# A change to a kernel

A Trainium2 kernel in raw Bass. Each change is traced through the code before it is run; then its result is given, and at the end why.

## The inputs

From the reference program:

~~~python
kernel_name = 'mk_flamingo_gated_d2_seqx_r8_7cd373'
~~~

The reference program's inputs, by name, type and shape:

~~~text
x: float32 [4, 256, 256]
ctx_512: float32 [4, 256, 64]
g_xattn: float32 [2]
g_ffn: float32 [2]
L0_xattn_q_norm_w: float32 [256]
L0_xattn_k_norm_w: float32 [64]
L0_xattn_w_out: float32 [256, 256]
L0_ffn_w1: float32 [1024, 256]
L0_ffn_b1: float32 [1024]
L0_ffn_w2: float32 [256, 1024]
L0_ffn_b2: float32 [256]
L1_xattn_Wq: float32 [2048, 256]
L1_xattn_w_kc_q: float32 [16, 128, 192]
L1_xattn_w_kc_kv: float32 [16, 128, 64]
L1_xattn_W_qr: float32 [16, 192, 64]
L1_xattn_W_kr: float32 [16, 64, 64]
L1_xattn_Wo: float32 [256, 2048]
L1_ffn_router_w: float32 [64, 256]
L1_ffn_gate_up_proj: float32 [64, 128, 256]
L1_ffn_down_proj: float32 [64, 256, 64]
L1_ffn_shared_gate_w: float32 [64, 256]
L1_ffn_shared_up_w: float32 [64, 256]
L1_ffn_shared_down_w: float32 [256, 64]
L1_ffn_shared_expert_gate_w: float32 [1, 256]
~~~

## The kernel

This version passes the check below. Parts that the changes do not touch are left out, as marked.

~~~python
from contextlib import ExitStack
import numpy as np
import concourse.bass as bass
from concourse import mybir
ALU = mybir.AluOpType
ACT = mybir.ActivationFunctionType
AX = mybir.AxisListType
F32 = mybir.dt.float32
F32R = mybir.dt.float32r
BF16 = mybir.dt.bfloat16
P = 128
SEQS, T, D = 4, 256, 256
TILES = SEQS * T // P
TOK = SEQS * T
DC = 64
KD = D // P
# ... lines 17 to 20 left out
QH, HD = 16, 16
GROUPS = 4
CHUNKS = QH * HD // P
HPC = QH // CHUNKS
PAIRS = QH // 2
DIAG = P + HD
HID = 1024
HK = HID // P
# ... lines 29 to 35 stand in the diff
TB = 2
BLK = TOK // TB
PARAMS = (("g", 4), ("qw", D), ("kw", DC), ("b1", HID), ("b2", D))
CONSTS = (("ident", P), ("causal", P), ("headmask", HPC), ("expertsel", E),
          ("cos0", 2 * HD), ("sin0", 2 * HD), ("cosk", 2 * DC), ("sink", 2 * DC),
          ("cosq", FCH * T), ("sinq", FCH * T))
def offsets(table):
    at, out = 0, {}
    for name, w in table:
# ... lines 45 to 47 left out
def shape_constants():
# ... lines 49 to 52 left out
        at, w = tabs[name]
# ... lines 54 to 59 left out
    t = np.arange(T, dtype=f32)
# ... lines 61 to 65 left out
    def signed(s):
        h = s.shape[-1] // 2
        return np.concatenate([-s[:, :h], s[:, h:]], -1)
    a0 = np.concatenate([angles(HD)] * 2, -1)
    put("cos0", by_tile(np.cos(a0)))
    put("sin0", by_tile(signed(np.sin(a0))))
    ak = np.repeat(angles(DC), 2, -1)
    put("cosk", by_tile(np.cos(ak)))
    put("sink", by_tile(signed(np.sin(ak))))
    aq = np.repeat(angles(LQ), 2, -1)
    cos, sin = np.cos(aq), np.sin(aq)
    cross = np.concatenate([sin[:, LQ // 2:], -sin[:, :LQ // 2]], -1)
    for name, a in (("cosq", cos), ("sinq", cross)):
        put(name, pair_order(np.stack([a.T, a.T])).transpose(1, 0, 2))
    return c
def pair_order(a):
    half = LQ // 2
    lo, hi = (a[:, n * half:(n + 1) * half].reshape((LQ,) + a.shape[2:]) for n in range(2))
# ... lines 84 to 86 left out
        self.eng, self.sem, self.per_round = eng, sem, per_round
# ... lines 88 to 97 left out
def flamingo_program(nc, x, ctx, consts, params, woutT, w1T, w2T, wq, wkcq, wqr, wkr, wkckv, woT,
# ... lines 99 to 101 left out
    with ExitStack() as stack:
        room = [stack]
        def sb(name, shape, dt=F32):
            return room[0].enter_context(nc.sbuf_tensor(name, shape, dt))
        def sem(name):
            return stack.enter_context(nc.semaphore(name))
        pair_bank = [stack.enter_context(nc.psum_tensor(f"pair_bank{i}", [P, 2, 512], F32)) for i in range(4)]
        bank = [pair_bank[i // 2][:, i % 2, :] for i in range(8)]
# ... lines 110 to 122 left out
        def const(name):
            at, w = tabs[name]
            return c_sb[:, at:at + w]
# ... lines 126 to 132 left out
        wqrT_sb = sb("wqrT_sb", [P, FCH * P])
        wkrT_sb = sb("wkrT_sb", [P, P])
        wkckv_sb = sb("wkckv_sb", [P, 2, DC])
        woT_sb = sb("woT_sb", [P, 2, D])
        w_mean = sb("w_mean", [P, 2])
        room[0] = ExitStack()
        kvtmp = sb("kvtmp", [P, TILES, DC])
        kn = sb("kn", [P, TILES, DC])
        kr = sb("kr", [P, TILES, DC])
        ktmp = sb("ktmp", [P, TILES, DC])
# ... lines 143 to 151 left out
        qT = [sb(f"qT{c}", [P, T]) for c in range(CHUNKS)]
        kT = [sb(f"kT{c}", [P, T]) for c in range(CHUNKS)]
        kpad = [sb(f"kpad{c}", [P, HPC, T]) for c in range(CHUNKS)]
# ... lines 155 to 160 left out
        oT = [sb(f"oT{c}", [P, T]) for c in range(CHUNKS)]
        wout_sb = sb("wout_sb", [P, KD, D])
        w1_raw = sb("w1_raw", [P, KD * HID])
        w2_raw = sb("w2_raw", [P, HK * D])
        w1q = sb("w1q", [P, KD, HID], BF16)
        w2q = sb("w2q", [P, HK, D], BF16)
# ... lines 167 to 173 left out
        aq = sb("aq", [P, TILES, D], BF16)
# ... lines 175 to 185 left out
        yb = [sb(f"yb{k}", [P, D]) for k in range(2)]
# ... lines 187 to 190 left out
        router_sb = sb("router_sb", [P, KD, E])
        wsg_sb = sb("wsg_sb", [P, KD, P])
        zeros_bf = sb("zeros_bf", [P, BLK], BF16)
        e_raw = [sb(f"e_raw{k}", [P, EW]) for k in range(2)]
        room[0] = ExitStack()
# ... lines 196 to 201 stand in the diff
        kv_both_hi = sb("kv_both_hi", [P, TILES, P], F32R)
        kv_both_lo = sb("kv_both_lo", [P, TILES, P], F32R)
        keys_hi = sb("keys_hi", [P, SEQS, 2, T], F32R)
        keys_lo = sb("keys_lo", [P, SEQS, 2, T], F32R)
        q_hi = sb("q_hi", [P, TOK], F32R)
        q_lo = sb("q_lo", [P, TOK], F32R)
        lprobs = [sb(f"lprobs{k}", [P, 2, T]) for k in range(4)]
        pT_hi = [sb(f"pT_hi{k}", [P, 2, 2, T], F32R) for k in range(2)]
        pT_lo = [sb(f"pT_lo{k}", [P, 2, 2, T], F32R) for k in range(2)]
# ... lines 211 to 213 left out
        ctxT = sb("ctxT", [P, HP * TOK])
        mout = sb("mout", [P, HP * D])
# ... lines 216 to 231 left out
        silu = [sb(f"silu{k}", [P, BLK]) for k in range(2)]
        sgate = [sb(f"sgate{k}", [P, BLK]) for k in range(2)]
        act_u = sb("act_u", [P, BLK])
        act_w = [sb(f"act_w{k}", [P, BLK]) for k in range(2)]
        act_hi = [sb(f"act_hi{k}", [P, BLK], F32R) for k in range(2)]
        act_lo = [sb(f"act_lo{k}", [P, BLK], F32R) for k in range(2)]
# ... lines 238 to 248 left out
        wq_in, wkcq_in, wqr_in = sem("wq_in"), sem("wkcq_in"), sem("wqr_in")
        wkr_in, wkckv_in, woT_in = sem("wkr_in"), sem("wkckv_in"), sem("woT_in")
        kv_own, kv_ready, kv_split = sem("kv_own"), sem("kv_ready"), sem("kv_split")
        keysT_ready, keys_hi_ready, keys_lo_ready, keys_zero = (
            sem("keysT_ready"), sem("keys_hi_ready"), sem("keys_lo_ready"), sem("keys_zero"))
        c_var, c_root, dve_c, xn_ready = sem("c_var"), sem("c_root"), sem("dve_c"), sem("xn_ready")
        hT_ready, hT_hi_ready, hT_lo_ready = sem("hT_ready"), sem("hT_hi_ready"), sem("hT_lo_ready")
        gq_ready, gq_sb = sem("gq_ready"), sem("gq_sb")
# ... lines 257 to 263 stand in the diff
        lpv_done, ctxT_sb, dve_l = sem("lpv_done"), sem("ctxT_sb"), sem("dve_l")
        x3_ready, x3_done = sem("x3_ready"), sem("x3_done")
        b_stats, c_stats = sem("b_stats"), sem("c_stats")
        w1_in, w2_in = sem("w1_in"), sem("w2_in")
# ... lines 268 to 313 left out
        def _(sp):
# ... lines 315 to 321 left out
            def latent_weights(hp, first):
                def load(dst, src, arrived, used, count):
# ... lines 324 to 326 left out
                    sp.dma_start(dst[:].rearrange("p a b -> p (a b)") if len(dst.shape) == 3 else dst[:], a).then_inc(arrived, 16)
# ... lines 328 to 337 left out
            if STOP >= 4:
# ... lines 339 to 350 left out
                for b in range(SEQS):
                    sp.wait_ge(x4_done, b + 1)
                    rows = out[b * T:(b + 1) * T, :].rearrange("(i p) d -> p i d", p=P)
                    sp.dma_start(rows, x_sb[:, 2 * b:2 * b + 2, :]).then_inc(stored, 16)
# ... lines 355 to 364 left out
        def attention_a_pool(g):
# ... lines 366 to 373 left out
            def repeat_keys(b):
# ... lines 375 to 379 left out
                for i in range(2):
                    src = kr[:, bass.ds(2 * b + i, 1), :].rearrange("p o (g d) -> p (o g) d", d=HD)
                    last = nc.gpsimd.tensor_copy(
                        krep[:, i], src.unsqueeze(2).broadcast_to([P, GROUPS, QH // GROUPS, HD]))
                last.then_inc(krep_ready, 1)
            def pads(b, c, first):
# ... lines 386 to 388 left out
                nc.gpsimd.tensor_tensor(
                    kpad[c][:], kT[c][:].unsqueeze(1).broadcast_to([P, HPC, T]),
                    const("headmask").unsqueeze(2).broadcast_to([P, HPC, T]), ALU.mult).then_inc(kpad_ready, 1)
# ... lines 392 to 395 left out
                for kt in range(2):
                    src = ctx_sb[:, bass.ds(2 * b + kt, 1), 2 * c * HD:2 * (c + 1) * HD]
                    src = src.rearrange("p o (g d) -> p (o g) d", d=HD).unsqueeze(2).broadcast_to([P, 2, 4, HD])
                    dst = vflat[c][kt].rearrange("p (g n) e -> p g n e", g=2)[:, :, :, 0:HD]
                    last = nc.gpsimd.tensor_copy(dst, src)
                last.then_inc(vpad_ready, 1)
            def ternary_weights():
                g.wait_ge(w_scale_ready, 1)
                own = OwnSteps(g, pool_w, 4)
                for n, (w, q) in enumerate(((w1_raw, w1q), (w2_raw, w2q))):
                    own(nc.gpsimd.tensor_scalar(w[:], w[:], w_scale[:, n:n + 1], ROUND, ALU.mult, ALU.add))
                    own(nc.gpsimd.tensor_scalar(w[:], w[:], ROUND + 1, ROUND - 1, ALU.min, ALU.max))
                    nc.gpsimd.tensor_scalar(q[:].rearrange("p k n -> p (k n)"), w[:], -ROUND, 1.0,
                                            ALU.add, ALU.mult).then_inc(wq_ready, 1)
# ... lines 410 to 414 left out
            with g.Fori(0, SEQS - 1) as b:
# ... lines 416 to 418 left out
        def latent_kv_pool(g):
            own = OwnSteps(g, kv_own, 4)
            half = DC // 2
            cos = const("cosk").rearrange("p (i d) -> p i d", d=DC).unsqueeze(1).broadcast_to([P, SEQS, 2, DC])
            sin = const("sink").rearrange("p (i d) -> p i d", d=DC)
# ... lines 424 to 426 left out
            for lo, other in ((0, half), (half, 0)):
                own(nc.gpsimd.tensor_tensor(t4[:, :, :, lo:lo + half], c4[:, :, :, other:other + half],
                                            sin[:, :, lo:lo + half].unsqueeze(1).broadcast_to([P, SEQS, 2, half]), ALU.mult))
            own(nc.gpsimd.tensor_tensor(kv4, c4, cos, ALU.mult))
            own(nc.gpsimd.tensor_tensor(kv4, kv4, t4, ALU.add))
            own.done()
            nc.gpsimd.tensor_copy(kv_both[:, :, 1, :], kv_both[:, :, 0, :]).then_inc(kv_ready, 1)
        def latent_pool(g):
            def low_gq(p):
# ... lines 436 to 445 stand in the diff
                rows = (slice(DC, P), slice(0, DC))[j]
                nc.gpsimd.memset(keys[rows, :, j, :].bitcast(F32), 0.0).then_inc(keys_zero, 1)
                g.wait_ge(keys_zero, n + 1)
            kv = kv_both[:].rearrange("p i j d -> p i (j d)")
# ... lines 450 to 455 left out
            with g.Fori(1, HP) as p:
# ... lines 457 to 459 left out
        def experts_pool(g):
# ... lines 461 to 474 left out
            with g.Fori(0, EP // 2 - 1) as i:
# ... lines 476 to 485 left out
        def mlp_pool(g):
            def quantise(t, k):
# ... lines 488 to 490 left out
                nc.gpsimd.tensor_tensor(hq[k][:], hrnd[k][:], round_col[:].broadcast_to([P, HID]),
# ... lines 492 to 494 left out
            with g.Fori(1, SEQS) as b:
# ... lines 496 to 506 left out
        def attention_a_act(act):
            def evacuate_qk(b, c, first):
                act.wait_ge(qkT_ready, CHUNKS * b + c + 1)
                if not first:
                    act.wait_ge(scores_ready, PAIRS * (b - 1) + 4 * (c + 1))
                    act.wait_ge(kpad_ready, CHUNKS * (b - 1) + c + 1)
                nc.scalar.copy(qT[c][:], bank[6][:, 0:T])
                nc.scalar.copy(kT[c][:], bank[6][:, T:2 * T]).then_inc(qkT_sb, 1)
# ... lines 515 to 523 left out
            def evacuate_pT(b, s, early):
# ... lines 525 to 527 left out
                nc.scalar.copy(probsT[s % 2][1][:], bank[5][:, 0:3 * P]).then_inc(pT_sb_act, 1)
            def evacuate_oT(b, c, first):
# ... lines 530 to 532 left out
                nc.scalar.copy(oT[c][:], bank[6 + c][:, 0:T]).then_inc(oT_ready, 1)
# ... lines 534 to 562 left out
        def mlp_act(act):
            act.wait_ge(b_var, 1)
            nc.scalar.activation(rstd[:], var_eps[:], ACT.Sqrt).then_inc(b_root, 1)
            for n in range(2):
                act.wait_ge(aT_ready, n + 1)
                src = bank[6 + n].bitcast(BF16).rearrange("p (k t) -> p k t", k=KD)
                nc.scalar.copy(aT[:, :, n * BLK:(n + 1) * BLK], src).then_inc(aT_sb, 1)
# ... lines 570 to 576 left out
            def evacuate(t, k):
# ... lines 578 to 580 left out
                nc.scalar.copy(hqT[k][:], bank[4].bitcast(BF16).rearrange("p (c t) -> p c t", c=HK)).then_inc(hqT_sb, 1)
# ... lines 582 to 593 left out
        def experts_act(act):
            def high_weights(n, k, first):
                if not first:
                    act.wait_ge(down_done, 2 * n - 2)
                nc.scalar.copy(e_hi[k][:], e_raw[k][:]).then_inc(e_hi_ready, 1)
            def select(n, k):
                src = const("expertsel")[:, bass.ds(2 * (n - 1), 2)].unsqueeze(2).broadcast_to([P, 2, EI])
                nc.scalar.copy(sel[k][:].rearrange("p (e i) -> p e i", e=2), src).then_inc(sel_ready, 1)
# ... lines 602 to 608 left out
            for n in range(KD * TB):
                act.wait_ge(hTd_ready, n + 1)
                nc.scalar.copy(hT[:, n // 2, (n % 2) * BLK:(n % 2 + 1) * BLK], bank[4 + n]).then_inc(hTd_sb, 1)
# ... lines 612 to 622 left out
            for n in range(TB):
                act.wait_ge(combT_ready, n + 1)
                nc.scalar.copy(combT[:, n * BLK:(n + 1) * BLK], bank[n]).then_inc(combT_sb, 1)
            with act.Fori(0, EP // 2 - 1) as i:
# ... lines 627 to 641 left out
            for n in range(KD * TB):
                nc.scalar.activation(hT[:, n // 2, (n % 2) * BLK:(n % 2 + 1) * BLK], bank[n], ACT.Copy,
                                     scale=tg[:, 3:4]).then_inc(acc_sb, 1)
        def latent_act(act):
            def evacuate_gq(p):
                act.wait_ge(gq_ready, p + 1)
                half = LQ // 2
                cut = P - half
                for dk in range(KD):
                    src = bank[6 + dk][:, 0:2 * LQ].rearrange("p (j s e) -> p j s e", j=2, s=2)
                    nc.scalar.copy(gq[:, dk, 0:2, 0:half], src[:, 0])
                    nc.scalar.copy(gq[:, dk, 0:2, half:P], src[:, 1, :, 0:cut])
                    last = nc.scalar.copy(gq[:, dk, 2, :].rearrange("p (s e) -> p s e", s=2), src[:, 1, :, cut:half])
                last.then_inc(gq_sb, 1)
                act.wait_ge(gq_sb, p + 1)
                nc.scalar.copy(gq_hi[:], gq[:]).then_inc(gq_hi_ready, 1)
# ... lines 658 to 666 stand in the diff
            def high_probs(hp, u, first):
                b, i = u // 2, u % 2
                act.wait_ge(lpT_ready, 2 * SEQS * hp + u + 1)
                if not (first and b < 2):
                    act.wait_ge(lpv_done, SEQS * hp + b - 1)
                nc.scalar.copy(pT_hi[b % 2][:, :, i, :], bank[2 + u % 2].rearrange("p (k t) -> p k t", k=2)
                               ).then_inc(pT_hi_ready, 1)
            def exps(hp, u, early):
# ... lines 675 to 678 left out
                for i in range(2):
                    last = nc.scalar.activation(lprobs[u % 4][:, i, :], bank[u % 2][:, i * T:(i + 1) * T], ACT.Exp,
                                                bias=lneg[u % 4][:, i:i + 1], accum_out=lsum[u % 4][:, i:i + 1])
                last.then_inc(lexp_done, 1)
            def evacuate_ctx(hp, b):
                act.wait_ge(lpv_done, SEQS * hp + b + 1)
                src = bank[4].rearrange("p (i j t) -> p i j t", i=2, j=2)
                for j in range(2):
                    rows = slice(j * DC, (j + 1) * DC)
# ... lines 688 to 711 stand in the diff
                    high_queries(hp + 1, 1)
                evacuate_ctx(hp, 3)
            evacuate_gq(0)
            for n in range(TB):
                act.wait_ge(keysT_ready, n + 1)
                for j in range(2):
                    rows = slice(j * DC, (j + 1) * DC)
# ... lines 719 to 737 stand in the diff
            if STOP >= 2:
                mlp_act(act)
            if STOP >= 3:
                latent_act(act)
            if STOP >= 4:
                experts_act(act)
        def attention_a_pe(pe):
            def transposes(b, c, first):
# ... lines 746 to 754 left out
                for i in range(2):
                    k_in = krep[:, i, 2 * c:2 * c + 2]
                    last = nc.tensor.transpose(bank[6][:, T + i * P:T + (i + 1) * P], k_in, ident)
                last.then_inc(qkT_ready, 1)
            def scores(b, s, early):
# ... lines 760 to 765 left out
                for j in range(2):
                    dst = pair_bank[s % 2][:, j]
                    nc.tensor.matmul(dst[:, 0:3 * P], ident_bf[:], mask[:], start=True, stop=False)
                    nc.tensor.matmul(dst[:, 0:P], qT[c][:, 0:P], kpad[c][:, h + j, 0:P], start=False, stop=False)
                    last = nc.tensor.matmul(dst[:, P:3 * P], qT[c][:, P:2 * P], kpad[c][:, h + j, :],
                                            start=False, stop=True)
                last.then_inc(scores_ready, 1)
            def turn_probs(b, s, first):
                pe.wait_ge(probs_ready, PAIRS * b + s + 1)
                for j in range(2):
                    if not (first and s == 0):
                        pe.wait_ge((pT_sb_dve, pT_sb_act)[j], PAIRS * b + s)
                    dst, src = bank[4 + j], probs[s % 4][:, j]
                    nc.tensor.transpose(dst[:, 0:P], src[:, 0:P], ident)
                    nc.tensor.transpose(dst[:, P:2 * P], src[:, P:2 * P], ident)
                    nc.tensor.transpose(dst[:, 2 * P:3 * P], src[:, 2 * P:3 * P], ident).then_inc(pT_ready, 1)
            def values(b, s, first):
                c = s // 4
                if s % 4 == 0:
                    pe.wait_ge(vpad_ready, CHUNKS * b + c + 1)
                    if c == 1 and first:
                        pe.wait_ge(w_scale_ready, 1)
                    if c == 1 and not first:
                        pe.wait_ge(x1_done, b)
                    if c == 0:
                        pe.wait_ge(qkT_sb, CHUNKS * (b + 1))
                pe.wait_ge(pT_sb_dve, PAIRS * b + s + 1)
                pe.wait_ge(pT_sb_act, PAIRS * b + s + 1)
                for j in range(2):
                    h = 2 * (s % 4) + j
                    cols = slice(h * P, (h + 1) * P)
                    nc.tensor.matmul(bank[6 + c][:, 0:T], vpad[c][0][:, cols], probsT[s % 2][j][:, 0:T],
                                     start=(h == 0), stop=False, skip_group_check=True)
                    last = nc.tensor.matmul(bank[6 + c][:, P:T], vpad[c][1][:, cols],
                                            probsT[s % 2][j][:, T:T + P],
                                            start=False, stop=(h == HPC - 1), skip_group_check=True)
                last.then_inc(pv_done, 1)
# ... lines 803 to 838 left out
        def mlp_pe(pe):
            for n in range(2):
                pe.wait_ge(aq_ready, 1)
                dst = bank[6 + n].bitcast(BF16).rearrange("p (k t) -> p k t", k=KD)
# ... lines 843 to 881 left out
        def experts_pe(pe):
# ... lines 883 to 890 left out
            pe.wait_ge(hTd_sb, KD * TB)
# ... lines 892 to 913 left out
            def up(n, blk, ek):
# ... lines 915 to 918 left out
                for dk in range(KD):
                    last = split_product(bank[5], slice(dk * 2 * P + P, (dk + 1) * 2 * P), hT_hi[:, dk, cols], hT_lo[:, dk, cols],
                                         ek, dk == 0, dk == KD - 1)
                last.then_inc(up_ready, 1)
            def routed(n, blk, ek):
# ... lines 924 to 927 left out
                nc.tensor.matmul(bank[6], sel[ek][:], combT[:, blk * BLK:(blk + 1) * BLK], start=True,
                                 stop=True).then_inc(weight_ready, 1)
            def down(t, blk, ek, stop=False):
                pe.wait_ge(act_hi_ready, t + 1)
                pe.wait_ge(act_lo_ready, t + 1)
                for f in range(KD):
                    last = split_product(bank[2 * f + blk], slice(EW - D + f * P, EW - D + (f + 1) * P), act_hi[blk][:],
# ... lines 935 to 937 left out
            for blk in range(TB):
# ... lines 939 to 943 left out
                for k in range(KD):
                    last = nc.tensor.matmul(bank[6], wsg_sb[:, k, :], hT[:, k, blk * BLK:(blk + 1) * BLK],
# ... lines 946 to 949 left out
            for n in range(TB):
# ... lines 951 to 954 left out
            pe.wait_ge(combT_sb, TB)
            for n in range(KD * TB):
                nc.tensor.matmul(bank[n], ident_bf[:], zeros_bf[:], start=True, stop=False, skip_group_check=True)
            down(0, 0, 0)
            with pe.Fori(0, EP // 2) as i:
                for k in range(2):
                    n, ek = 2 * i + 1 + k, 1 - k
                    for blk in range(TB):
# ... lines 963 to 967 left out
            for b in range(SEQS):
                blk = b // 2
                pe.wait_ge(acc_sb, KD * TB if blk else KD * TB - 1)
                for i in range(2):
                    for f in range(KD):
                        at = (2 * b + i) * P
                        last = nc.tensor.transpose(bank[4 + b][:, i * D + f * P:i * D + (f + 1) * P], hT[:, f, at:at + P], ident)
                last.then_inc(y_turned, 1)
        def latent_pe(pe):
            def fold_queries(p, first):
# ... lines 978 to 1006 stand in the diff
                n, f = v // FCH, v % FCH
# ... lines 1008 to 1016 stand in the diff
                                                start=(dk == 0 and m == 0), stop=(dk == KD - 1 and m == 2))
                last.then_inc(lq_ready, 1)
            def reduced(p, n):
                if n == 0:
                    pe.wait_ge(mout_sb, p + 1)
                else:
                    pe.wait_ge(q_lo_ready, TB * p + 1)
                pe.wait_ge(roped, 2 * (TB * p + n + 1))
                for f in range(FCH):
                    last = nc.tensor.matmul(bank[5], qk[:, f, :], own_cos[n][:, f, :],
                                            start=(f == 0), stop=(f == FCH - 1))
                last.then_inc(qr_done, 1)
            def scores(hp, u, early):
                b = u // 2
                if u % SEQS == 0:
                    pe.wait_ge(q_lo_ready, TB * hp + u // SEQS + 1)
                if not early:
                    pe.wait_ge(lexp_done, 2 * SEQS * hp + u - 1)
                cols = slice(u * P, (u + 1) * P)
# ... lines 1036 to 1039 left out
            def turn_probs(hp, u, early):
# ... lines 1041 to 1043 left out
                for kt in range(2):
                    for j in range(2):
                        last = nc.tensor.transpose(bank[2 + u % 2][:, kt * T + j * P:kt * T + (j + 1) * P],
                                                   lprobs[u % 4][:, j, kt * P:(kt + 1) * P], ident)
                last.then_inc(lpT_ready, 1)
            def values(hp, b, first):
                pe.wait_ge(pT_lo_ready, 2 * SEQS * hp + 2 * b + 2)
                if not (first and b == 0):
                    pe.wait_ge(ctxT_sb, SEQS * hp + b)
                for kt in range(2):
                    for m, (kv, p) in enumerate(((kv_both_hi, pT_hi), (kv_both_lo, pT_hi), (kv_both_hi, pT_lo))):
# ... lines 1055 to 1080 stand in the diff
                if not last:
                    reduced(p, 1)
                values(hp, 3, False)
            pe.wait_ge(x2_done, TILES)
            fold_queries(0, True)
            pe.wait_ge(kv_ready, 1)
            for n in range(TB):
                for i in range(4):
# ... lines 1089 to 1095 stand in the diff
                for i in range(4):
# ... lines 1097 to 1116 stand in the diff
            for i in range(TILES):
                if i >= 4:
                    pe.wait_ge(x3_done, i - 3)
                for hp in range(HP):
                    last = nc.tensor.matmul(bank[i % 4][:, 0:D], ctxT[:, hp * TOK + i * P:hp * TOK + (i + 1) * P],
                                            mout[:, hp * D:(hp + 1) * D], start=(hp == 0), stop=(hp == HP - 1))
# ... lines 1123 to 1132 left out
        def attention_a_dve(dve):
# ... lines 1134 to 1143 left out
            link(nc.vector.tensor_scalar(var_eps[:], v, EPS, None, ALU.add))
            link(nc.vector.reciprocal(rstd[:], var_eps[:]))
            link(nc.vector.tensor_tensor(var_eps[:], v, rstd[:], ALU.mult))
            link(nc.vector.tensor_scalar(var_eps[:], var_eps[:], EPS, None, ALU.add))
            link(nc.vector.reciprocal(var_eps[:], var_eps[:]))
            link(nc.vector.tensor_tensor(rkr[:, 0:TILES], rstd[:], var_eps[:], ALU.mult))
            dve.wait_ge(ctx_in, 16)
            link(nc.vector.tensor_tensor(ktmp[:], ctx_sb[:], ctx_sb[:], ALU.mult))
            link(nc.vector.tensor_reduce(rk[:, 0:TILES], ktmp[:], AX.X, ALU.add))
            link(nc.vector.tensor_scalar(rk[:, 0:TILES], rk[:, 0:TILES], 1.0 / DC, EPS, ALU.mult, ALU.add))
# ... lines 1154 to 1157 left out
            nc.vector.tensor_copy(mask[:].rearrange("p (a k) -> p a k", a=3)[:, 0:3:2],
                                  const("causal").unsqueeze(1).broadcast_to([P, 2, P])).then_inc(consts_made, 1)
            dve.wait_ge(par_in, 16)
            def rope_tables(cos, sin, w, heads, scale):
                hw = HD // 2
                c3 = const("cos0").rearrange("p (i d) -> p i d", d=HD)
                s3 = const("sin0").rearrange("p (i d) -> p i d", d=HD)
                w3 = w.rearrange("p (h d) -> p h d", d=HD)
                for i in range(2):
                    nc.vector.scalar_tensor_tensor(out=cos[:, i], in0=c3[:, i].unsqueeze(1).broadcast_to([P, heads, HD]),
                                                   scalar=scale, in1=w3, op0=ALU.mult, op1=ALU.mult)
                    for lo, other in ((0, hw), (hw, 0)):
                        last = nc.vector.scalar_tensor_tensor(
                            out=sin[:, i, :, lo:lo + hw],
                            in0=s3[:, i, lo:lo + hw].unsqueeze(1).broadcast_to([P, heads, hw]),
                            scalar=scale, in1=w3[:, :, other:other + hw], op0=ALU.mult, op1=ALU.mult)
# ... lines 1174 to 1190 left out
            nc.vector.tensor_tensor(kr[:], kr[:], ktmp[:], ALU.add).then_inc(kr_ready, 1)
# ... lines 1192 to 1197 left out
            def rotate_queries(b, first):
# ... lines 1199 to 1208 left out
                nc.vector.tensor_tensor(qrot[:], qrot[:], qtmp[:], ALU.add).then_inc(qrot_ready, 1)
# ... lines 1210 to 1230 left out
            def residual(b):
                dve.wait_ge(wout_done, b + 1)
                xs = x_sb[:, bass.ds(2 * b, 2), :].rearrange("p i d -> p (i d)")
                nc.vector.scalar_tensor_tensor(out=xs, in0=bank[7][:], scalar=tg[:, 0:1], in1=xs,
                                               op0=ALU.mult, op1=ALU.add).then_inc(x1_done, 1)
# ... lines 1236 to 1265 left out
        def mlp_dve(dve):
# ... lines 1267 to 1271 left out
            nc.vector.tensor_scalar(var_eps[:], mv[:, :, 1], EPS, None, ALU.add).then_inc(b_var, 1)
# ... lines 1273 to 1288 left out
            def before_gelu(t, k):
# ... lines 1290 to 1292 left out
                nc.vector.scalar_tensor_tensor(
                    out=pre[k][:], in0=pair_bank[k][:].rearrange("p a n -> p (a n)"), scalar=adeq[:, bass.ds(t, 1)],
                    in1=param("b1"), op0=ALU.mult, op1=ALU.add).then_inc(pre_ready, 1)
            def row_scale(t, k):
# ... lines 1297 to 1301 left out
                nc.vector.tensor_scalar(hscale[k][:], hinv[k][:], 127.0, None, ALU.mult).then_inc(hscale_ready, 1)
                own_h(nc.vector.tensor_scalar(hdeq[k][:], hmax[k][:], w_mean[:, 1:2], 1.0 / 127.0, ALU.mult, ALU.mult))
            def residual(t, k):
                dve.wait_ge(y_ready, t + 1)
                nc.vector.scalar_tensor_tensor(out=yb[k][:], in0=bank[6 + k][:, 0:D], scalar=hdeq[k][:, 0:1],
                                               in1=param("b2"), op0=ALU.mult, op1=ALU.add).then_inc(yb_ready, 1)
                dve.wait_ge(yb_ready, t + 1)
                xs = x_sb[:, bass.ds(t, 1), :].rearrange("p o d -> p (o d)")
                nc.vector.scalar_tensor_tensor(out=xs, in0=yb[k][:], scalar=tg[:, 2:3], in1=xs,
                                               op0=ALU.mult, op1=ALU.add).then_inc(x2_done, 1)
# ... lines 1312 to 1325 left out
        def layer_norm(dve, own, var_ready, root_ready, normed):
# ... lines 1327 to 1329 left out
            nc.vector.tensor_scalar(var_eps[:], mv[:, :, 1], EPS, None, ALU.add).then_inc(var_ready, 1)
# ... lines 1331 to 1336 left out
        def experts_dve(dve):
# ... lines 1338 to 1340 left out
            dve.wait_ge(hTd_sb, KD * TB)
# ... lines 1342 to 1348 left out
            nc.vector.tensor_tensor(logits[:], lg, rmax[:].unsqueeze(2).broadcast_to([P, TILES, E]),
# ... lines 1350 to 1357 left out
            link(nc.vector.tensor_reduce(tsum[:], top8[:], AX.X, ALU.add))
            link(nc.vector.reciprocal(tinv[:], tsum[:]))
            link(nc.vector.scalar_tensor_tensor(out=comb[:], in0=chosen[:], scalar=0.0, in1=rexp[:],
                                                op0=ALU.is_lt, op1=ALU.mult))
            link(nc.vector.tensor_tensor(comb[:], comb[:], tinv[:].unsqueeze(2).broadcast_to([P, TILES, E]), ALU.mult))
# ... lines 1363 to 1366 left out
            def weigh(t, k, weights, ready, count):
                dve.wait_ge(silu_done, t + 1)
                dve.wait_ge(up_ready, t + 1)
                nc.vector.tensor_tensor(act_u[:], silu[k][:], bank[5], ALU.mult).then_inc(up_used, 1)
# ... lines 1371 to 1374 left out
                nc.vector.tensor_tensor(act_w[k][:], act_u[:], weights, ALU.mult).then_inc(act_ready, 1)
# ... lines 1376 to 1381 left out
            with dve.Fori(0, EP) as i:
# ... lines 1383 to 1385 left out
            for b in range(SEQS):
                dve.wait_ge(y_turned, b + 1)
                xs = x_sb[:, 2 * b:2 * b + 2, :].rearrange("p i d -> p (i d)")
                nc.vector.tensor_tensor(xs, bank[4 + b], xs, ALU.add).then_inc(x4_done, 1)
        def latent_dve(dve):
# ... lines 1391 to 1394 left out
            dve.wait_ge(keys_hi_ready, TB)
            for n in range(TB):
                for j in range(2):
                    rows = slice(j * DC, (j + 1) * DC)
                    to = (rows, slice(2 * n, 2 * n + 2), j)
                    last = nc.vector.tensor_tensor(keys_lo[to], bank[4 + n][rows].rearrange("p (b t) -> p b t", b=2),
                                                   keys_hi[to].bitcast(F32), ALU.subtract)
            last.then_inc(keys_lo_ready, 1)
            for n in range(KD * TB):
                dve.wait_ge(hT_hi_ready, n + 1)
                to = (slice(0, P), n % 2, slice(n // 2 * BLK, (n // 2 + 1) * BLK))
# ... lines 1406 to 1431 stand in the diff
                                        ALU.max, negate=True).then_inc(lneg_ready, 1)
            def normalise(hp, u):
                dve.wait_ge(lexp_done, 2 * SEQS * hp + u + 1)
                soft(nc.vector.reciprocal(linv[u % 4][:], lsum[u % 4][:]))
                for i in range(2):
                    last = nc.vector.tensor_scalar(lprobs[u % 4][:, i, :], lprobs[u % 4][:, i, :],
                                                   linv[u % 4][:, i:i + 1], None, ALU.mult)
# ... lines 1439 to 1444 left out
            def low_queries(p, n):
                dve.wait_ge(q_hi_ready, TB * p + n + 1)
                cols = slice(n * BLK, (n + 1) * BLK)
                nc.vector.tensor_tensor(q_lo[:, cols], bank[5], q_hi[:, cols].bitcast(F32),
                                        ALU.subtract).then_inc(q_lo_ready, 1)
            def pair(hp, last):
                soft.round(hp)
                n = 2 * SEQS
                for u in range(n):
# ... lines 1454 to 1466 stand in the diff
                low_probs(hp, 7)
                if not last:
                    low_queries(hp + 1, 1)
            for v in range(2 * FCH):
                turn(0, v, True)
            low_queries(0, 0)
            low_queries(0, 1)
            pair(0, False)
            with dve.Fori(1, HP - 1) as hp:
                pair(hp, False)
            pair(HP - 1, True)
            for i in range(TILES):
                dve.wait_ge(x3_ready, i + 1)
                nc.vector.scalar_tensor_tensor(out=x_sb[:, i, :], in0=bank[i % 4][:, 0:D], scalar=tg[:, 1:2],
                                               in1=x_sb[:, i, :], op0=ALU.mult, op1=ALU.add).then_inc(x3_done, 1)
# ... lines 1482 to 1492 left out
def laid_out(i):
    f = {k: np.ascontiguousarray(v) for k, v in i.items()}
    c = np.ascontiguousarray
    def rows(*vs):
        return c(np.broadcast_to(np.concatenate([v.reshape(-1) for v in vs])[None], (P, sum(v.size for v in vs))))
    wqr = f["L1_xattn_W_qr"]
    both = np.zeros((HP, 2, LQ, P), wqr.dtype)
# ... lines 1500 to 1502 left out
    wkrT = np.zeros((HP, 2, LR, 2, DC), wqr.dtype)
    for j in range(2):
        wkrT[:, j, :, j] = f["L1_xattn_W_kr"][j::2].transpose(0, 2, 1)
    gu = f["L1_ffn_gate_up_proj"].reshape(EP, 2, 2, EI, D)
    shared = np.zeros((1, 2, 2, EI, D), gu.dtype)
# ... lines 1508 to 1510 left out
    dn = f["L1_ffn_down_proj"].reshape(EP, 2, D, EI)
    sdn = np.zeros((1, 2, D, EI), dn.dtype)
    sdn[0, 0] = f["L1_ffn_shared_down_w"]
    dn = np.concatenate([sdn, dn], 0).transpose(0, 1, 3, 2).reshape(EP + 1, P, D)
    kmaj = lambda w: c(w.T.reshape(-1, P, w.shape[0]).transpose(1, 0, 2))
    return {
        "x": f["x"].reshape(TOK, D), "ctx": f["ctx_512"].reshape(TOK, DC),
        "consts": shape_constants(),
        "params": rows(f["g_xattn"], f["g_ffn"], f["L0_xattn_q_norm_w"], f["L0_xattn_k_norm_w"],
                       f["L0_ffn_b1"], f["L0_ffn_b2"]),
        "woutT": kmaj(f["L0_xattn_w_out"]), "w1T": kmaj(f["L0_ffn_w1"]), "w2T": kmaj(f["L0_ffn_w2"]),
        "wq": c(f["L1_xattn_Wq"].reshape(HP, 2, LK, D).transpose(0, 2, 1, 3).reshape(HP, LK, -1)),
        "wkcq": c(f["L1_xattn_w_kc_q"].reshape(HP, 2, LK, LQ).transpose(0, 2, 1, 3).reshape(HP, LK, -1)),
        "wqr": c(wqrT.reshape(HP, P, FCH * P)), "wkr": c(wkrT.reshape(HP, P, P)),
        "wkckv": c(f["L1_xattn_w_kc_kv"].reshape(HP, 2, LK, DC).transpose(0, 2, 1, 3).reshape(HP, LK, -1)),
# ... lines 1526 to 1541 left out
~~~

## The check

Each version is built for the chip and then run in the instruction-level simulator with its race detector on. The run must end, and the outputs must be finite and agree with the reference within bounds. A version can fail by a data race, a semaphore race, a deadlock, NaN or inf, wrong values, a read of memory that it has not written, or a refusal by the build. The simulator fills memory that was never written with NaN and refuses most reads of bytes that still belong to an earlier tile. The race detector takes semaphore waits and drains, with what follows from them, as order. Queue order serves between TensorE's matmuls and transposes, except in the row-tile case below; on another engine it does not order a compute instruction's write after an earlier compute instruction's read, whatever the distance. It also counts as data races, when nothing orders them, two engines on one PSUM bank and 32-partition quadrant, reads included; two matmuls from different row tiles of one tiling mode into one bank and quadrant; and two Pool instructions in which different Q7 cores both read or both write the same 16 partitions, the cores being counted from each operand's start partition. A wait on an engine's compute instruction covers its earlier compute instructions. Most reads of SBUF or PSUM bytes last written under another tensor's name are refused, padding included.

## Change 1, to the kernel above

~~~diff
--- before.py
+++ after.py
@@ -29,7 +29,7 @@
 LH, LK, LQ, LR = 16, 128, 192, 64
 HP = LH // 2
 FCH = 2 * LQ // P
-QUERY_UNITS = ((), (), (), (0, 1), (2,), (3, 4), (5,), ())
+QUERY_UNITS = ((), (0,), (1,), (2,), (3,), (4,), (5,), ())
 E, EI, TOPK = 64, 64, 8
 EP = E // 2
 EW = KD * 2 * P + D
@@ -196,6 +196,7 @@
         gq = sb("gq", [P, KD, FCH, P])
         gq_hi = sb("gq_hi", [P, KD, FCH, P], F32R)
         gq_lo = sb("gq_lo", [P, KD, FCH, P], F32R)
+        q_raw = [sb(f"q_raw{k}", [P, BLK]) for k in range(2)]
         own_cos = [sb(f"own_cos{n}", [P, FCH, BLK]) for n in range(TB)]
         partner_sin = [sb(f"partner_sin{n}", [P, FCH, BLK]) for n in range(TB)]
         qk = sb("qk", [P, FCH, P])
@@ -257,7 +258,8 @@
         mout_ready, mout_sb = sem("mout_ready"), sem("mout_sb")
         qk_ready, qk_sb = sem("qk_ready"), sem("qk_sb")
         gq_hi_ready, gq_lo_ready = sem("gq_hi_ready"), sem("gq_lo_ready")
-        lq_ready, lq_turned, roped = sem("lq_ready"), sem("lq_turned"), sem("roped")
+        lq_ready, q_raw_ready, cos_done, sin_done, roped = (
+            sem("lq_ready"), sem("q_raw_ready"), sem("cos_done"), sem("sin_done"), sem("roped"))
         qr_done, q_hi_ready, q_lo_ready = sem("qr_done"), sem("q_hi_ready"), sem("q_lo_ready")
         ls_ready, lneg_ready, lexp_done, lprobs_ready = sem("ls_ready"), sem("lneg_ready"), sem("lexp_done"), sem("lprobs_ready")
         lpT_ready, pT_hi_ready, pT_lo_ready = sem("lpT_ready"), sem("pT_hi_ready"), sem("pT_lo_ready")
@@ -436,10 +438,26 @@
                 g.wait_ge(gq_hi_ready, p + 1)
                 nc.gpsimd.tensor_tensor(gq_lo[:], gq[:], gq_hi[:].bitcast(F32), ALU.subtract).then_inc(gq_lo_ready, 1)
             def rope(p, n):
-                for part, after in ((slice(0, 2), 2), (slice(2, 3), 3)):
-                    g.wait_ge(lq_turned, 6 * p + 3 * n + after)
-                    nc.gpsimd.tensor_tensor(own_cos[n][:, part], own_cos[n][:, part], partner_sin[n][:, part],
-                                            ALU.add).then_inc(roped, 1)
+                steps = 4 * (TB * p + n)
+                by_seq = lambda a: a.rearrange("p (b t) -> p b t", b=2)
+                def partner(f, dst, rows, to, step):
+                    shape = [rows.stop - rows.start, 2, T]
+                    nc.gpsimd.tensor_tensor(by_seq(dst[to]), by_seq(q_raw[(FCH * n + f) % 2][rows]),
+                                            sin[rows, f].unsqueeze(1).broadcast_to(shape), ALU.mult).then_inc(sin_done, 1)
+                    g.wait_ge(sin_done, steps + step)
+                every, low, high = slice(0, P), slice(0, P // 2), slice(P // 2, P)
+                for f in range(2):
+                    g.wait_ge(q_raw_ready, 6 * p + FCH * n + f + 1)
+                    partner(f, partner_sin[n][:, 1 - f], every, every, f + 1)
+                g.wait_ge(cos_done, 6 * p + FCH * n + 2)
+                nc.gpsimd.tensor_tensor(own_cos[n][:, 0:2], own_cos[n][:, 0:2], partner_sin[n][:, 0:2],
+                                        ALU.add).then_inc(roped, 1)
+                g.wait_ge(q_raw_ready, 6 * p + FCH * n + 3)
+                partner(2, partner_sin[n][:, 2], low, high, 3)
+                partner(2, partner_sin[n][:, 2], high, low, 4)
+                g.wait_ge(cos_done, 6 * p + FCH * n + 3)
+                nc.gpsimd.tensor_tensor(own_cos[n][:, 2], own_cos[n][:, 2], partner_sin[n][:, 2], ALU.add).then_inc(roped, 1)
+            sin = const("sinq").rearrange("p (c t) -> p c t", c=FCH)
             g.wait_ge(x2_done, TILES)
             for n in range(4):
                 keys, j = (keys_hi, keys_lo)[n // 2], n % 2
@@ -658,9 +676,16 @@
             def evacuate_mout(p):
                 act.wait_ge(mout_ready, p + 1)
                 nc.scalar.copy(mout[:, bass.ds(p * D, D)], bank[5][:, 0:D]).then_inc(mout_sb, 1)
+            def evacuate_raw(p, v, first):
+                act.wait_ge(lq_ready, 6 * p + v + 1)
+                if not (first and v < 2):
+                    n, f = (v - 2) // FCH, (v - 2) % FCH
+                    act.wait_ge(cos_done, 6 * p + v - 1)
+                    act.wait_ge(sin_done, 4 * (TB * p + n) + (1, 2, 4)[f])
+                nc.scalar.copy(q_raw[v % 2][:], bank[6 + v % 2]).then_inc(q_raw_ready, 1)
             def evacuate_qk(p):
                 act.wait_ge(qk_ready, p + 1)
-                nc.scalar.copy(qk[:], bank[6][:, 0:FCH * P].rearrange("p (c d) -> p c d", c=FCH)).then_inc(qk_sb, 1)
+                nc.scalar.copy(qk[:], bank[5][:, 0:FCH * P].rearrange("p (c d) -> p c d", c=FCH)).then_inc(qk_sb, 1)
             def high_queries(p, n):
                 act.wait_ge(qr_done, TB * p + n + 1)
                 nc.scalar.copy(q_hi[:, n * BLK:(n + 1) * BLK], bank[5]).then_inc(q_hi_ready, 1)
@@ -688,24 +713,28 @@
                     dst = ctxT[rows, bass.ds(hp * TOK + b * T, T)].rearrange("p (i t) -> p i t", i=2)
                     last = nc.scalar.copy(dst, src[rows, :, j, :])
                 last.then_inc(ctxT_sb, 1)
-            def pair(hp, first, last):
+            def pair(hp, first, fold, last):
                 for u in range(2 * SEQS):
                     exps(hp, u, first and u < 4)
                     if u >= 2:
                         high_probs(hp, u - 2, first)
-                    if u in (5, 7):
-                        evacuate_ctx(hp, (u - 5) // 2)
+                    if not last:
+                        for v in QUERY_UNITS[u]:
+                            evacuate_raw(hp + 1, v, False)
+                    if u == 6:
+                        evacuate_ctx(hp, 0)
                     if last:
                         continue
-                    if u == 0:
-                        evacuate_gq(hp + 1)
                     if u == 1:
                         evacuate_qk(hp + 1)
-                    if u == 2:
+                    if u == 3:
                         evacuate_mout(hp + 1)
-                    if u == 7:
+                    if u == 6:
                         high_queries(hp + 1, 0)
+                evacuate_ctx(hp, 1)
                 high_probs(hp, 6, first)
+                if fold:
+                    evacuate_gq(hp + 2)
                 high_probs(hp, 7, first)
                 evacuate_ctx(hp, 2)
                 if not last:
@@ -719,19 +748,25 @@
                     last = nc.scalar.copy(keys_hi[rows, 2 * n:2 * n + 2, j, :],
                                           bank[4 + n][rows].rearrange("p (b t) -> p b t", b=2))
                 last.then_inc(keys_hi_ready, 1)
-            evacuate_qk(0)
             act.wait_ge(c_var, 1)
             nc.scalar.activation(rstd[:], var_eps[:], ACT.Sqrt).then_inc(c_root, 1)
             for n in range(KD * TB):
                 act.wait_ge(hT_ready, n + 1)
                 nc.scalar.copy(hT_hi[:, n % 2, (n // 2) * BLK:(n // 2 + 1) * BLK], bank[n]).then_inc(hT_hi_ready, 1)
+            evacuate_qk(0)
+            evacuate_raw(0, 0, True)
             evacuate_mout(0)
+            for v in range(1, 5):
+                evacuate_raw(0, v, True)
             high_queries(0, 0)
+            evacuate_raw(0, 5, True)
+            evacuate_gq(1)
             high_queries(0, 1)
-            pair(0, True, False)
-            with act.Fori(1, HP - 1) as hp:
-                pair(hp, False, False)
-            pair(HP - 1, False, True)
+            pair(0, True, True, False)
+            with act.Fori(1, HP - 2) as hp:
+                pair(hp, False, True, False)
+            pair(HP - 2, False, False, False)
+            pair(HP - 1, False, False, True)
         @block.scalar
         def _(act):
             attention_a_act(act)
@@ -978,29 +1013,29 @@
                 pe.wait_ge(wq_in, 16 * p + 16)
                 pe.wait_ge(wkcq_in, 16 * p + 16)
                 if not first:
-                    pe.wait_ge(lq_turned, 6 * p)
+                    pe.wait_ge(q_raw_ready, 6 * p)
                 for dk in range(KD):
                     for j in range(2):
                         last = nc.tensor.matmul(bank[6 + dk][:, j * LQ:(j + 1) * LQ], wq_sb[:, j, dk * P:(dk + 1) * P],
                                                 wkcq_sb[:, j, :], start=True, stop=True)
                 last.then_inc(gq_ready, 1)
-            def fold_output(p, first):
+            def fold_output(p):
                 pe.wait_ge(wkckv_in, 16 * p + 16)
                 pe.wait_ge(woT_in, 16 * p + 16)
+                pe.wait_ge(qk_sb, p + 1)
+                for j in range(2):
+                    last = nc.tensor.matmul(bank[5][j * DC:(j + 1) * DC, 0:D], wkckv_sb[:, j, :], woT_sb[:, j, :],
+                                            start=True, stop=True)
+                last.then_inc(mout_ready, 1)
+            def fold_keys(p, first):
+                pe.wait_ge(wqr_in, 16 * p + 16)
+                pe.wait_ge(wkr_in, 16 * p + 16)
                 if first:
                     pe.wait_ge(keys_lo_ready, 1)
                 else:
                     pe.wait_ge(q_lo_ready, TB * p)
-                for j in range(2):
-                    last = nc.tensor.matmul(bank[5][j * DC:(j + 1) * DC, 0:D], wkckv_sb[:, j, :], woT_sb[:, j, :],
-                                            start=True, stop=True)
-                last.then_inc(mout_ready, 1)
-            def fold_keys(p):
-                pe.wait_ge(wqr_in, 16 * p + 16)
-                pe.wait_ge(wkr_in, 16 * p + 16)
-                pe.wait_ge(gq_sb, p + 1)
                 for f in range(FCH):
-                    last = nc.tensor.matmul(bank[6][:, f * P:(f + 1) * P], wqrT_sb[:, f * P:(f + 1) * P], wkrT_sb[:],
+                    last = nc.tensor.matmul(bank[5][:, f * P:(f + 1) * P], wqrT_sb[:, f * P:(f + 1) * P], wkrT_sb[:],
                                             start=True, stop=True)
                 last.then_inc(qk_ready, 1)
             def queries(p, v):
@@ -1008,9 +1043,8 @@
                 cols = slice(n * BLK, (n + 1) * BLK)
                 if v == 0:
                     pe.wait_ge(gq_lo_ready, p + 1)
-                    pe.wait_ge(qk_sb, p + 1)
                 if v >= 2:
-                    pe.wait_ge(lq_turned, 6 * p + v - 1)
+                    pe.wait_ge(q_raw_ready, 6 * p + v - 1)
                 for dk in range(KD):
                     for m, (w, h) in enumerate(((gq_hi, hT_hi), (gq_lo, hT_hi), (gq_hi, hT_lo))):
                         last = nc.tensor.matmul(bank[6 + v % 2], w[:, dk, f, :], h[:, dk, cols],
@@ -1055,26 +1089,27 @@
                         last = nc.tensor.matmul(bank[4], kv[:, 2 * b + kt, :], p[b % 2][:, kt].rearrange("p i t -> p (i t)"),
                                                 start=(kt == 0 and m == 0), stop=(kt == 1 and m == 2))
                 last.then_inc(lpv_done, 1)
-            def pair(hp, first, last):
-                n, p = 2 * SEQS, hp + 1
-                for u in range(n):
+            def pair(hp, first, fold, last):
+                p = hp + 1
+                for u in range(2 * SEQS):
                     scores(hp, u, first and u < 2)
                     if u >= 2:
                         turn_probs(hp, u - 2, first and u < 4)
-                    if u in (4, 6):
-                        values(hp, u // 2 - 2, first)
+                    if not last:
+                        for v in QUERY_UNITS[u]:
+                            queries(p, v)
+                    if u in (5, 7):
+                        values(hp, (u - 5) // 2, first)
                     if last:
                         continue
-                    if u == 0:
-                        fold_queries(p, False)
                     if u == 1:
-                        fold_keys(p)
-                    if u == 2:
-                        fold_output(p, False)
-                    for v in QUERY_UNITS[u]:
-                        queries(p, v)
-                    if u == 6:
+                        fold_keys(p, False)
+                    if u == 3:
+                        fold_output(p)
+                    if u == 5:
                         reduced(p, 0)
+                if fold:
+                    fold_queries(hp + 2, False)
                 turn_probs(hp, 6, False)
                 values(hp, 2, False)
                 turn_probs(hp, 7, False)
@@ -1089,7 +1124,6 @@
                     last = nc.tensor.transpose(bank[4 + n][:, i * P:(i + 1) * P],
                                                kv_both[:, 4 * n + i].rearrange("p j d -> p (j d)"), ident)
                 last.then_inc(keysT_ready, 1)
-            fold_keys(0)
             pe.wait_ge(xn_ready, 1)
             for n in range(KD * TB):
                 half, k = n // 2, n % 2
@@ -1097,20 +1131,24 @@
                     last = nc.tensor.transpose(bank[n][:, i * P:(i + 1) * P],
                                                xn[:, 4 * half + i, k * P:(k + 1) * P], ident)
                 last.then_inc(hT_ready, 1)
-            fold_output(0, True)
+            fold_keys(0, True)
             for v in range(2 * FCH):
                 if v % FCH == 0:
                     pe.wait_ge(hT_lo_ready, v // FCH * KD + KD)
                 queries(0, v)
+                if v == 0:
+                    fold_output(0)
                 if v == 4:
                     reduced(0, 0)
+            fold_queries(1, False)
             reduced(0, 1)
             pe.wait_ge(keys_zero, 4)
             pe.wait_ge(kv_split, 2)
-            pair(0, True, False)
-            with pe.Fori(1, HP - 1) as hp:
-                pair(hp, False, False)
-            pair(HP - 1, False, True)
+            pair(0, True, True, False)
+            with pe.Fori(1, HP - 2) as hp:
+                pair(hp, False, True, False)
+            pair(HP - 2, False, False, False)
+            pair(HP - 1, False, False, True)
             pe.wait_ge(ctxT_sb, SEQS * HP)
             pe.wait_ge(mout_sb, HP)
             pe.wait_ge(lexp_done, 2 * SEQS * HP)
@@ -1406,26 +1444,14 @@
                 nc.vector.tensor_tensor(hT_lo[to], bank[n], hT_hi[to].bitcast(F32), ALU.subtract).then_inc(hT_lo_ready, 1)
             soft = OwnSteps(dve, dve_l, 2 * SEQS)
             cos = const("cosq").rearrange("p (c t) -> p c t", c=FCH)
-            sin = const("sinq").rearrange("p (c t) -> p c t", c=FCH)
             def turn(p, v, first):
                 n, f = v // FCH, v % FCH
-                dve.wait_ge(lq_ready, 6 * p + v + 1)
+                dve.wait_ge(q_raw_ready, 6 * p + v + 1)
                 if f == 0 and not first:
                     dve.wait_ge(qr_done, TB * (p - 1) + n + 1)
-                by_seq = lambda a: a.rearrange("p (b t) -> p b t", b=2)
-                src = by_seq(bank[6 + v % 2])
-                def times(dst, table, rows, to):
-                    shape = [rows.stop - rows.start, 2, T]
-                    return nc.vector.tensor_tensor(by_seq(dst[to]), src[rows], table[rows, f].unsqueeze(1).broadcast_to(shape),
-                                                   ALU.mult)
-                every, low, high = slice(0, P), slice(0, P // 2), slice(P // 2, P)
-                times(own_cos[n][:, f], cos, every, every)
-                if f < 2:
-                    last = times(partner_sin[n][:, 1 - f], sin, every, every)
-                else:
-                    times(partner_sin[n][:, 2], sin, low, high)
-                    last = times(partner_sin[n][:, 2], sin, high, low)
-                last.then_inc(lq_turned, 1)
+                nc.vector.tensor_tensor(own_cos[n][:, f].rearrange("p (b t) -> p b t", b=2),
+                                        q_raw[v % 2][:].rearrange("p (b t) -> p b t", b=2),
+                                        cos[:, f].unsqueeze(1).broadcast_to([P, 2, T]), ALU.mult).then_inc(cos_done, 1)
             def maxima(hp, u):
                 dve.wait_ge(ls_ready, 2 * SEQS * hp + u + 1)
                 nc.vector.tensor_reduce(lneg[u % 4][:], bank[u % 2].rearrange("p (i k) -> p i k", i=2), AX.X,
@@ -1454,13 +1480,12 @@
                     maxima(hp, u)
                     if u >= 1:
                         normalise(hp, u - 1)
+                    if not last:
+                        for v in QUERY_UNITS[u]:
+                            turn(hp + 1, v, False)
                     if u >= 2:
                         low_probs(hp, u - 2)
-                    if last:
-                        continue
-                    for v in QUERY_UNITS[u]:
-                        turn(hp + 1, v, False)
-                    if u == 7:
+                    if u == 6 and not last:
                         low_queries(hp + 1, 0)
                 normalise(hp, 7)
                 low_probs(hp, 6)
~~~

### Trace

1. The diff, hunk by hunk.
- `QUERY_UNITS`: unit v now sits at u = v+1.
- New SBUF tiles `q_raw[0..1]`, [128, 512] fp32.
- `lq_turned` is replaced by `q_raw_ready`, `cos_done`, `sin_done`.
- Pool `rope`: gains the sin products, two of them with shifted partitions.
- ACT: new `evacuate_raw` (banks 6/7 to `q_raw`); `evacuate_qk` reads bank 5.
- ACT `pair`: reordered, with a `fold` flag and `evacuate_gq(hp + 2)`.
- ACT prologue reordered; loop is `Fori(1, HP - 2)`.
- PE: `fold_keys` writes bank 5; waits of the three folds change.
- PE `queries`: drops `qk_sb`, waits on `q_raw_ready`.
- PE `pair` and prologue: `values` at u = 5, 7; `fold_queries` one pair ahead.
- DVE `turn`: only the cos product, from `q_raw`.
- DVE `pair`: `turn` earlier, `low_queries(hp + 1, 0)` at u = 6.

2. Constants and counts. TOK = 1024, BLK = 512, FCH = 3, HP = 8. Folds of gq: p = 0 and 1 in the prologue, then pair 0 and loop trips 1..5 give p = 2..7. That is eight, on PE and ACT alike. Each p adds 6 to `q_raw_ready` and `cos_done`, 8 to `sin_done`, 4 to `roped`. Growth in SBUF is 4 KiB per partition; the total cannot be formed from the printed lines.

3. Is `q_raw[v % 2]` overwritten while still read? ACT waits `cos_done >= 6p+v-1`, which is `turn` of unit v-2, and waits on `sin_done`.
- p=0, v=2: n=0, f=0, value 1, the product of unit 0.
- p=0, v=4: n=0, f=2, value 4, both halves of unit 2.
- p=1, v=0: n=-1, f=1, value 4·1+2 = 6, unit 4 of p=0.
- p=1, v=1: n=-1, f=2, value 8, unit 5 of p=0.
- p=7, v=5: n=1, f=0, value 4·15+1 = 61, unit 3.
Pool's index `(FCH * n + f) % 2` equals v % 2. Both readers wait `q_raw_ready >= 6p+v+1` before the first read. All five cases name the right reader.

4. Banks 6 and 7. `queries(p, v>=2)` waits `q_raw_ready >= 6p+v-1`, the ACT copy of unit v-2 from the same bank. `fold_queries(p)` waits `6p`, the last copy of the pair before. `queries(p, 0)` waits `gq_lo_ready >= p+1`, which follows `gq_hi_ready`, which follows `act.wait_ge(gq_sb, p + 1)`; so both banks are evacuated for units 0 and 1. DVE and Pool do not touch these banks any more. `gq`, `gq_hi` are rewritten after `gq_ready`, hence after `queries(p-1, 5)` completed. Closed.

5. Bank 5. The chain per p: `fold_keys` (waits `keys_lo_ready` or `q_lo_ready >= 2p`), `evacuate_qk` (`qk_ready`), `fold_output` (`qk_sb >= p+1`), `evacuate_mout`, `reduced(p, 0)` (`mout_sb`), `high_queries`, `low_queries`, `reduced(p, 1)` (`q_lo_ready >= 2p+1`). The removed `qk_sb` wait in `queries` is replaced by the one in `fold_output`, issued before `reduced` reads `qk`. 384 columns fit one bank. Every link has its wait.

6. Can the new order deadlock? Prologue: `reduced(0, 0)` needs `roped >= 2`, which needs `q_raw_ready >= 3` and `cos_done >= 3`; ACT issues raw 0..4 before `high_queries(0, 0)`. DVE's `turn(0, 5)` needs raw 5, which follows `high_queries(0, 0)` and needs `sin_done >= 5` from `rope(0, 1)`. `fold_queries(1)` needs `q_raw_ready >= 6`, then `reduced(0, 1)` follows. In a pair: PE u=5 needs raw 2 and `evacuate_mout` (ACT u=3) and `low_probs(1)` (DVE u=3). `values(hp, 1)` at u=7 needs `ctxT_sb >= 4hp+1`, given at ACT u=6. `high_probs(hp, 6)` needs `lpv_done >= 4hp+2`, given at PE u=7. `values(hp, 2)` needs `evacuate_ctx(hp, 1)`, first after the ACT loop. The calling order of `low_gq` and `rope`, and the SP weight loads, are left out. The printed lines hold no cycle.

7. Legality of the new Pool operands. `q_raw`, `sin` and `partner_sin` are all SBUF, so the PSUM ban on GpSimd is kept. Both inputs of `partner` use the same `rows`, so they start on the same partition. On an output that starts on another partition than the inputs of a Pool `tensor_tensor`, the Trainium skill does not say; this stays open as a possible refusal.

8. Pool neighbours in `rope(0, 0)`, steps = 0:
- A: `partner(0, …, every, every, 1)`, then wait `sin_done >= 1`.
- B: `partner(1, …, every, every, 2)`, then wait `sin_done >= 2`.
- C: after `cos_done >= 2`, the add into `own_cos[0][:, 0:2]`, `.then_inc(roped, 1)`; Pool never waits on `roped`.
- D: after `q_raw_ready >= 3`, `partner(2, partner_sin[n][:, 2], low, high, 3)`, then wait `sin_done >= 3`.
- E: `partner(2, …, high, low, 4)`, then wait `sin_done >= 4`.
- F: add on chunk 2.
C reads what A and B wrote, behind `sin_done >= 2`. E follows the wait on D, which covers C too. F follows the wait on E. The next `rope` starts with full-width operands, with the same cores as F. Rewrites of `partner_sin[n]` one p later lie behind several `sin_done` waits. The pair C, D remains.

9. Which cores write which partitions in C and D? C writes partitions 0..127 from start 0, so core 4 writes 64..79, and cores 5..7 write 80..127. D's output is `dst[high]`, starting at 64; counted from that start, core 0 writes 64..79, and cores 1..3 write 80..127. Different cores write the same 16 partitions. The bytes differ (`own_cos` against `partner_sin`), but the check states its rule by partitions. The Trainium skill, "GPSIMD Engine Reference", states that consecutive Pool instructions are no barrier between the cores, so queue order gives nothing here.

10. Does `g.wait_ge(q_raw_ready, 6 * p + FCH * n + 3)` imply that C finished? Value 3 comes from `evacuate_raw(0, 2)`, which waits `lq_ready >= 3`, `cos_done >= 1`, `sin_done >= 1`. `sin_done >= 1` is A only. `queries(0, 2)` depends on `q_raw_ready >= 1`, `gq_lo_ready`, `qk_sb` and `hT_lo_ready`; the first PE wait on `roped` is in `reduced(0, 0)`, after unit 4. For n=1: value 6 waits `sin_done >= 5`, again A, and PE has seen only `roped >= 2`, while C of n=1 gives 3. For p=7, n=1: `sin_done >= 61` is A once more. Nothing orders C before D on any trip.

11. Values. D and E reproduce the removed `times(…, low, high)` and `times(…, high, low)` with the same table rows; A and B reproduce `partner_sin[n][:, 1 - f]`. The arithmetic matches the old DVE code term by term.

12. Weighing. Steps 3 to 6 and 11 close. Step 7 leaves a possible build refusal that the printed material does not establish. Steps 9 and 10 find an unordered pair of Pool instructions in which different cores write partitions 64..127; it is missing an edge on every schedule and is first met in `rope(0, 0)`. The residual doubt is whether the detector also asks for overlapping bytes. The forecast is a data race between the add C and the shifted product D.

Verdict before the run: it fails with a data race (chance of passing: 14 in 100).

### Result

The version failed with a data race.

~~~text
RaceCondition: Serialization hazard (Pool instruction with Q7 core 4 writing SBUF partitions 64-79 then Pool instruction with Q7 core 0 writing SBUF partitions 64-79): the earlier instruction is Pool instruction #71 and engine Pool is only synchronized with Pool instructions through #70 when the current instruction issues; two Q7 cores both reading, or both writing, the same 16 SBUF partitions at the same time can corrupt data and hang the Pool engine (seen on trn2 hardware). Make the Pool engine wait for the earlier instruction's completion before it issues the current one.
Earlier instruction:
I-292 :  PL TensorTensor wait:S[cos_done]>=2 out=[dt.float32@own_cos0_set:[[1536, 128], [1, 1024]]] in=[dt.float32@own_cos0_set:[[1536, 128], [1, 1024]], dt.float32@partner_sin0_set:[[1536, 128], [1, 1024]]] op=AluOpType.add  update:S[roped]++1
Current instruction:
I-294 :  PL TensorTensor wait:S[q_raw_ready]>=3 out=[dt.float32@partner_sin0_set+99328:[[1536, 64], [1, 512]]] in=[dt.float32@q_raw0_set:[[512, 64], [1, 512]], dt.float32@c_sb_set+1928:[[2184, 64], [0, 2], [1, 256]]] op=AluOpType.mult  update:S[sin_done]++1
~~~

## Trying a fix

Step 9 found this fault and step 10 its missing edge. The message's #71 (I-292) is C, incrementing `roped`; I-294 is D, whose `q_raw_ready` >= 3 leaves Pool synchronized only through #70. Cores 4 and 0 meet on 64-79. D needs a wait on C's own `roped` increment.

~~~diff
--- before.py
+++ after.py
@@ -453,4 +453,5 @@
                 nc.gpsimd.tensor_tensor(own_cos[n][:, 0:2], own_cos[n][:, 0:2], partner_sin[n][:, 0:2],
                                         ALU.add).then_inc(roped, 1)
+                g.wait_ge(roped, 2 * (TB * p + n) + 1)
                 g.wait_ge(q_raw_ready, 6 * p + FCH * n + 3)
                 partner(2, partner_sin[n][:, 2], low, high, 3)
~~~

Each `rope` adds two to `roped`, so the awaited count is exactly C's: 1 and 3 for p = 0, 61 and 63 for p = 7. C does not depend on D, so the wait adds no cycle. D to E and E to F already have `sin_done` waits, and the next `rope` is full width. The remaining risk is another fault later in the run, in the reordered pairs or against left-out weight loads; the traced chains make a pass likely. Chance of passing: 84 in 100.

The patched version passed the check.

The pass confirms that a Pool wait on the add's own `roped` increment supplies the missing order; the patched version was not run on a chip. It cures the fault and keeps all of the change, giving up only the overlap of the add with the shifted product. The forecast's counts for p = 7 are false: with `2 * (TB * p + n) + 1` and TB = 2 they are 29 and 31, not 61 and 63.

## Why change 1 failed

The deciding rule is the check's: two Pool instructions in which different Q7 cores both write the same 16 partitions need a wait or an explicit drain between them, with the cores counted from each operand's start partition. In the earlier kernel both adds of `rope` were full-width, and the half-width products ran on DVE. The message says that such a pair can corrupt data and hang Pool on trn2 hardware.

The trace in hindsight. Steps 9 and 10 decided it, and both hold. The result settles step 12's doubt: the detector does not require overlapping bytes, since the two outputs lie in different tensors. The pass settles step 7: the build accepts a Pool output that starts at another partition than its inputs, as the patched version keeps those lines. It also supports steps 3 to 6 and 11 in the simulator. Step 2's counts of `sin_done` and `roped` per p, and step 6, rested on the left-out calls of `rope` and `low_gq`; step 6 rested on the left-out SP weight loads as well.

To carry over. When a change puts in a Pool instruction whose operand starts at a different partition than an operand of another Pool instruction, list the cores per 16 partitions for both. Where different cores both read or both write the same 16 partitions, check that Pool itself waits, directly or through a chain, on the earlier one's completion, or drains, before it issues the later one, even when the two touch different tensors or are not adjacent.
